# Splitting and reordering the first expert's row loads at the start of the expert phase

A Trainium2 kernel in raw Bass, reviewed for correctness before it was run.

## The reference

~~~python
import numpy as np
import jax
import jax.numpy as jnp
def _softmax(x, axis=-1):
    return jax.nn.softmax(x, axis=axis)
def _gelu(x):
    return jax.nn.gelu(x, approximate=True)
def _silu(x):
    return jax.nn.silu(x)
def _sigmoid(x):
    return jax.nn.sigmoid(x)
def _layernorm(x, axis=-1, eps=1e-05):
    m = jnp.mean(x, axis=axis, keepdims=True)
    v = jnp.var(x, axis=axis, keepdims=True)
    return (x - m) / jnp.sqrt(v + eps)
def _scatter_add(tgt, idx, src, axis=0):
    return tgt.at[idx].add(src)
def _segment_sum(src, seg, n):
    return jax.ops.segment_sum(src, seg, n)
kernel_name = 'mk_gps_d1_gnn_r8_bba2ab'
def setup_inputs(seed: int=0):
    np.random.seed(seed)
    _w = jnp.asarray
    def _rec_inputs():
        import jax
        import jax.numpy as jnp
        _gk = jax.random.key(seed)
        x = -0.0002117 + 1 * jax.random.normal(jax.random.fold_in(_gk, 1), (6250, 256), jnp.float32)
        src = jax.random.randint(jax.random.fold_in(_gk, 2), (200000,), 0, 6250, jnp.int32)
        dst = jax.random.randint(jax.random.fold_in(_gk, 3), (200000,), 0, 6250, jnp.int32)
        _o = jnp.argsort(dst, stable=True)
        src = src[_o]
        dst = dst[_o]
        return (x, src, dst)
    x, src, dst = _rec_inputs()
    def _L0_gnn_setup():
        import jax, jax.numpy as jnp
        import numpy as np
        N_NODES = 12500
        N_EDGES = 200000
        IN_FEATS = 256
        OUT_FEATS = 64
        NHEAD = 4
        ALPHA = 0.2
        key = jax.random.key(seed)
        k1, k2, k3, k4, k5, k6 = jax.random.split(key, 6)
        stdv_w = np.sqrt(6.0 / (IN_FEATS + OUT_FEATS * NHEAD))
        stdv_a = np.sqrt(6.0 / (NHEAD + OUT_FEATS))
        return {'x': jax.random.normal(k1, (N_NODES, IN_FEATS), dtype=jnp.float32), 'W': jax.random.uniform(k2, (IN_FEATS, OUT_FEATS * NHEAD), minval=-stdv_w, maxval=stdv_w, dtype=jnp.float32), 'a_l': jax.random.uniform(k3, (1, NHEAD, OUT_FEATS), minval=-stdv_a, maxval=stdv_a, dtype=jnp.float32), 'a_r': jax.random.uniform(k4, (1, NHEAD, OUT_FEATS), minval=-stdv_a, maxval=stdv_a, dtype=jnp.float32), 'row': jax.random.randint(k5, (N_EDGES,), 0, N_NODES, dtype=jnp.int32), 'col': jax.random.randint(k6, (N_EDGES,), 0, N_NODES, dtype=jnp.int32)}
    _L0_gnn_all = _L0_gnn_setup()
    _L0_gnn_in = {k: v for k, v in _L0_gnn_all.items() if k in ('W', 'a_l', 'a_r')}
    del _L0_gnn_all
    def _L0_mix_setup():
        import jax, jax.numpy as jnp
        import numpy as np
        HEADS = 8
        DIM_HEAD = 64
        EPS = 1e-05
        def _inst_norm_lastdim(t):
            mu = jnp.mean(t, axis=-1, keepdims=True)
            var = jnp.mean(jnp.square(t - mu), axis=-1, keepdims=True)
            return (t - mu) * jax.lax.rsqrt(var + EPS)
        key = jax.random.key(seed)
        k1, k2, k3, k4 = jax.random.split(key, 4)
        b, n, dim = (4, 1024, 256)
        inner = HEADS * DIM_HEAD
        x = jax.random.normal(k1, (b, n, dim), dtype=jnp.float32)
        Wqkv = jax.random.normal(k2, (3 * inner, dim), dtype=jnp.float32) * (1.0 / np.sqrt(dim))
        Wout = jax.random.normal(k3, (dim, inner), dtype=jnp.float32) * (1.0 / np.sqrt(inner))
        bout = jax.random.normal(k4, (dim,), dtype=jnp.float32) * 0.01
        return {'x': x, 'Wqkv': Wqkv, 'Wout': Wout, 'bout': bout}
    _L0_mix_all = _L0_mix_setup()
    _L0_mix_in = {k: v for k, v in _L0_mix_all.items() if k in ('Wqkv', 'Wout', 'bout')}
    del _L0_mix_all
    def _L0_ffn_setup():
        import math
        import jax, jax.numpy as jnp
        import numpy as np
        CAPACITY_FACTOR = 1.25
        key = jax.random.key(seed)
        ks = jax.random.split(key, 5)
        B, L, D, F, E = (8, 1024, 256, 1024, 8)
        h = jax.random.normal(ks[0], (B, L, D), dtype=jnp.float32)
        gate_w = jax.random.normal(ks[1], (D, E), dtype=jnp.float32) * 0.02
        gate_b = jnp.zeros((E,), dtype=jnp.float32)
        w1 = jax.random.normal(ks[2], (E, D, F), dtype=jnp.float32) * (1.0 / math.sqrt(D))
        b1 = jnp.zeros((E, F), dtype=jnp.float32)
        w2 = jax.random.normal(ks[3], (E, F, D), dtype=jnp.float32) * (1.0 / math.sqrt(F))
        b2 = jnp.zeros((E, D), dtype=jnp.float32)
        return {'h': h, 'gate_w': gate_w, 'gate_b': gate_b, 'w1': w1, 'b1': b1, 'w2': w2, 'b2': b2}
    _L0_ffn_all = _L0_ffn_setup()
    _L0_ffn_in = {k: v for k, v in _L0_ffn_all.items() if k in ('gate_w', 'gate_b', 'w1', 'b1', 'w2', 'b2')}
    del _L0_ffn_all
    return {'x': x, 'src': src, 'dst': dst, 'L0_gnn_W': _L0_gnn_in['W'], 'L0_gnn_a_l': _L0_gnn_in['a_l'], 'L0_gnn_a_r': _L0_gnn_in['a_r'], 'L0_mix_Wqkv': _L0_mix_in['Wqkv'], 'L0_mix_Wout': _L0_mix_in['Wout'], 'L0_mix_bout': _L0_mix_in['bout'], 'L0_ffn_gate_w': _L0_ffn_in['gate_w'], 'L0_ffn_gate_b': _L0_ffn_in['gate_b'], 'L0_ffn_w1': _L0_ffn_in['w1'], 'L0_ffn_b1': _L0_ffn_in['b1'], 'L0_ffn_w2': _L0_ffn_in['w2'], 'L0_ffn_b2': _L0_ffn_in['b2']}
def reference(x, src, dst, L0_gnn_W, L0_gnn_a_l, L0_gnn_a_r, L0_mix_Wqkv, L0_mix_Wout, L0_mix_bout, L0_ffn_gate_w, L0_ffn_gate_b, L0_ffn_w1, L0_ffn_b1, L0_ffn_w2, L0_ffn_b2):
    import jax
    import jax.numpy as jnp
    def _L0_gnn_ref(x, W, a_l, a_r, row, col):
        import jax, jax.numpy as jnp
        import numpy as np
        N_NODES = 12500
        N_EDGES = 200000
        IN_FEATS = 256
        OUT_FEATS = 64
        NHEAD = 4
        ALPHA = 0.2
        n = x.shape[0]
        h = (x @ W).reshape(n, NHEAD, OUT_FEATS)
        h = jnp.where(jnp.isnan(h), 0.0, h)
        h_l = (a_l * h).sum(-1)
        h_r = (a_r * h).sum(-1)
        e = h_l[row] + h_r[col]
        e = jnp.where(e > 0, e, ALPHA * e)
        m = jax.ops.segment_max(e, row, num_segments=n)
        m = jnp.where(jnp.isfinite(m), m, 0.0)
        ex = jnp.exp(e - m[row])
        denom = jax.ops.segment_sum(ex, row, num_segments=n)
        att = ex / (denom[row] + 1e-16)
        msg = att[:, :, None] * h[col]
        out = jax.ops.segment_sum(msg, row, num_segments=n)
        return out.reshape(n, NHEAD * OUT_FEATS)
    def _L0_mix_ref(x, Wqkv, Wout, bout):
        import jax, jax.numpy as jnp
        import numpy as np
        HEADS = 8
        DIM_HEAD = 64
        EPS = 1e-05
        def _inst_norm_lastdim(t):
            mu = jnp.mean(t, axis=-1, keepdims=True)
            var = jnp.mean(jnp.square(t - mu), axis=-1, keepdims=True)
            return (t - mu) * jax.lax.rsqrt(var + EPS)
        b, n, dim = x.shape
        qkv = jnp.einsum('bnc,fc->bnf', x, Wqkv)
        q, k, v = jnp.split(qkv, 3, axis=-1)
        def to_heads(t):
            return t.reshape(b, n, HEADS, DIM_HEAD).transpose(0, 2, 1, 3)
        q, k, v = (to_heads(q), to_heads(k), to_heads(v))
        k = _inst_norm_lastdim(k)
        v = _inst_norm_lastdim(v)
        dots = jnp.einsum('bhnd,bhne->bhde', k, v)
        out = jnp.einsum('bhnd,bhde->bhne', q, dots) / n
        out = out.transpose(0, 2, 1, 3).reshape(b, n, HEADS * DIM_HEAD)
        return jnp.einsum('bnf,cf->bnc', out, Wout) + bout
    def _L0_ffn_ref(h, gate_w, gate_b, w1, b1, w2, b2):
        import math
        import jax, jax.numpy as jnp
        import numpy as np
        CAPACITY_FACTOR = 1.25
        B, L, D = h.shape
        E = gate_w.shape[1]
        T = B * L
        C = max(1, math.ceil(CAPACITY_FACTOR * T / E))
        x = h.reshape(T, D)
        logits = x @ gate_w + gate_b
        probs = jax.nn.softmax(logits, axis=-1)
        idx = jnp.argmax(probs, axis=-1)
        prb = jnp.take_along_axis(probs, idx[:, None], axis=1)[:, 0]
        one_hot = jax.nn.one_hot(idx, E, dtype=jnp.float32)
        pos = (jnp.cumsum(one_hot, axis=0) * one_hot).sum(-1).astype(jnp.int32) - 1
        kept = pos < C
        pos_safe = jnp.where(kept, pos, C)
        buf = jnp.zeros((E, C, D), dtype=h.dtype).at[idx, pos_safe].set(x, mode='drop')
        hmid = jax.nn.relu(jnp.einsum('ecd,edf->ecf', buf, w1) + b1[:, None, :])
        ybuf = jnp.einsum('ecf,efd->ecd', hmid, w2) + b2[:, None, :]
        pos_g = jnp.minimum(pos, C - 1)
        y_tok = ybuf[idx, pos_g] * (prb * kept)[:, None]
        y = y_tok.reshape(B, L, D)
        y = jnp.nan_to_num(y, nan=0.0, posinf=10000.0, neginf=-10000.0)
        return y
    xn = _layernorm(x, axis=-1)
    x = x + _L0_gnn_ref(xn, L0_gnn_W, L0_gnn_a_l, L0_gnn_a_r, src, dst) + _L0_mix_ref(xn[None], L0_mix_Wqkv, L0_mix_Wout, L0_mix_bout)[0]
    x = x + _L0_ffn_ref(_layernorm(x, axis=-1)[None], L0_ffn_gate_w, L0_ffn_gate_b, L0_ffn_w1, L0_ffn_b1, L0_ffn_w2, L0_ffn_b2)[0]
    return x
_drawn_inputs = setup_inputs
def setup_inputs(seed=0):
    import zlib
    import numpy as np
    out = dict(_drawn_inputs(seed))
    spreads = {'L0_ffn_gate_b': (0.0, 0.1), 'L0_ffn_b1': (0.0, 0.727), 'L0_ffn_b2': (0.0, 0.516)}
    factors = {'L0_mix_bout': 4.528}
    for name, (base, spread) in spreads.items():
        noise = np.random.default_rng([zlib.crc32(name.encode()), seed]).standard_normal(out[name].shape)
        drawn = base * np.exp(spread * noise) if base else spread * noise
        out[name] = jnp.asarray(drawn.astype(out[name].dtype))
    for name, factor in factors.items():
        out[name] = (out[name] * factor).astype(out[name].dtype)
    return out
~~~

## The kernel before

This version passed the check below.

Parts that the change does not touch are left out, as marked.

~~~python
from contextlib import ExitStack
import concourse.bass as bass
from concourse import mybir
F32 = mybir.dt.float32
I32 = mybir.dt.int32
BF16 = mybir.dt.bfloat16
ALU = mybir.AluOpType
ACT = mybir.ActivationFunctionType
AX = mybir.AxisListType.X
RMAX = bass.bass_isa.ReduceOp.max
ds = bass.ds
P = 128
NODES, D, EDGES = 6250, 256, 200000
HEADS, HD = 4, 64
MH, INNER = 8, 512
EXPERTS, FF = 8, 1024
CAP = -(-5 * NODES // (4 * EXPERTS))
ALPHA, EPS = 0.2, 1e-5
NT = -(-NODES // P)
CT = 7
CH = NT // CT
LAST = NODES - (NT - 1) * P
KC = D // P
ROW = D + HEADS
DB = 13
KEY_ONE = 1 << 29
PAD_SRC = (1 << DB) - 1
LB = 11
COLS = 1 << LB
SHORT = EDGES // P
REST = EDGES - SHORT * P
GT, HT = 8, 4
GROUPS = -(-EDGES // (GT * P))
ET = GROUPS * GT
GB = (GT * P).bit_length() - 1
RING = 4
PASS = 4
HOTS = 4
STEPS = -(-(EDGES // (GT * P) + NT) // PASS) * PASS
AHEAD = STEPS + HOTS - NT - GROUPS
TB = 6
TILE_BEFORE, TILE_NEXT, TILE_AHEAD, GROUP_NEXT = 0, TB, 2 * TB, 3 * TB
PARTS = 3
KVT = NT + 1
KV_FIRST, KV_AFTER = 15, {1: 3, 3: 3, 5: 3, 7: 1}
MIXER_AFTER, MIX_AFTER = 7, {8: 3, 9: 8, 10: 4, 11: 7, 12: 3}
assert KV_FIRST + sum(KV_AFTER.values()) == sum(MIX_AFTER.values()) == KVT // 2
PRIME = 16
def setup_consts(nc, m):
    ctx = ExitStack()
    with ctx:
        made = ctx.enter_context(nc.semaphore("c_made"))
# ... lines 53 to 74 left out
def node_rows(nc, m, x, W, a_l, a_r, slots, src, dst, Wqkv):
    ctx = ExitStack()
    with ctx:
        sem = lambda n: ctx.enter_context(nc.semaphore(n))
        sb = lambda n, s, d=F32: ctx.enter_context(nc.sbuf_tensor(n, s, d))
        x_in = [sem(f"n_x{g}") for g in range(CH)]
        x_ready, w_in, a_in, padded, zeroed = sem("n_xready"), sem("n_w"), sem("n_a"), sem("n_pad"), sem("n_zero")
        filled, loaded = sem("n_fill"), sem("n_load")
        measured, var_ok, std_ok = sem("n_meas"), sem("n_var"), sem("n_std")
        xn_ok, xt_ok, xs_ok, timed, saved = (sem(f"n_{n}") for n in ("xn", "xt", "xs", "timed", "saved"))
# ... lines 85 to 101 left out
        psx, psh = m.ps[0:2], m.ps[2:4]
        zw = slots.shape[0] * D // P
        slots_flat = slots.rearrange("s d -> (s d)").rearrange("(p f) -> p f", p=P)
        MEASURES, NORMS, LINKS = 2, CT + 1, 4
        block = ctx.enter_context(nc.Block())
# ... lines 107 to 109 left out
        def _(sp):
# ... lines 111 to 123 left out
            for t, d in ((m.src_sb, src), (m.dst_sb, dst)):
                sp.dma_start(t[:, 0:SHORT], d[0:SHORT * P].rearrange("(p f) -> p f", p=P)).then_inc(loaded, 16)
                sp.dma_start(t[0:REST, SHORT:SHORT + 1],
                             d[SHORT * P:EDGES].rearrange("(p f) -> p f", f=1)).then_inc(loaded, 16)
            sp.dma_start(m.w_nat[:, :, :],
                         Wqkv[INNER:3 * INNER, :].rearrange("(j p) c -> p j c", p=P)).then_inc(loaded, 16)
            sp.wait_ge(padded, 1)
            sp.dma_start(x_all[0:LAST, (NT - 1) * D:NT * D], x[(NT - 1) * P:NODES, :]).then_inc(x_in[CH - 1], 16)
# ... lines 132 to 146 left out
            sp.wait_ge(zeroed, 32)
            sp.wait_ge(loaded, 80)
        @block.vector
        def _(dve):
# ... lines 151 to 290 left out
def edge_sort(nc, m, Wqkv, Wout, bout):
    ctx = ExitStack()
    with ctx:
        sem = lambda n: ctx.enter_context(nc.semaphore(n))
        sb = lambda n, s, d=F32: ctx.enter_context(nc.sbuf_tensor(n, s, d))
# ... lines 296 to 329 left out
        PAIRS = INNER // P
# ... lines 331 to 433 left out
        def _(dve):
# ... lines 435 to 530 left out
            code_v = code[:, :].rearrange("q (r c) -> q c r", c=COLS // P)
            rows = ET * P // COLS
            for q in range(4):
                dve.wait_ge(turned, 4 * (len(turns) - 1) + q + 1)
                last = nc.vector.tensor_copy(code_v[:, 4 * q:4 * q + 4, :].bitcast(F32),
                                             m.ps[q][:, :].rearrange("q (c r) -> q c r", r=P)[:, :, 0:rows])
            then(last)
            nc.vector.tensor_scalar(m.dst_of[:, :], code[:, :], PAD_SRC, None, ALU.bitwise_and)
# ... lines 539 to 553 left out
            then(nc.vector.tensor_reduce(tiles_begun[:, 2:4], begun[:, 1, :, 0:NT], AX, ALU.add))
            marks["rows"] = done[0]
            dve.wait_ge(turned, 4 * len(turns) + 2)
            nc.vector.memset(m.tile_at[:, 0:1], NT)
# ... lines 558 to 575 left out
        def _(pe):
# ... lines 577 to 664 left out
            nc.tensor.matmul(m.ps[4][:, 0:NT + 1], m.ones[:, :], belows[:, :], start=True,
                             stop=True).then_inc(turned, 1)
            pe.wait_ge(stage_done, marks["rows"])
            for c in range(4):
                last = nc.tensor.matmul(m.ps[5][0:1, c * P:(c + 1) * P], tiles_begun[:, c:c + 1], m.ident[:, :],
                                        start=True, stop=True)
            last.then_inc(turned, 1)
def attention_steps(nc, m):
    ctx = ExitStack()
    with ctx:
        sem = lambda n: ctx.enter_context(nc.semaphore(n))
        sb = lambda n, s, d=F32: ctx.enter_context(nc.sbuf_tensor(n, s, d))
# ... lines 677 to 679 left out
        arrived = sem("e_arrived")
        rows = sb("e_rows", [P, RING * GT * ROW])
        index = [sb(f"e_index{q}", [P, RING * GT], I32) for q in range(2)]
        rel_ok, hot_ok, turned_ok, back_ok, src_ok = (sem(f"e_{n}") for n in ("rel", "hot", "turned", "back", "src"))
# ... lines 684 to 704 left out
        def _(pool):
            ROUND = RING * GT
            def take_index(n, q):
                nc.gpsimd.tensor_copy(index[q][:, :], m.dst_of[:, ds(n * ROUND, ROUND)]).then_inc(index_ok, 1)
            def round_of(n, q, more):
                for s in range(RING):
# ... lines 711 to 718 left out
                    for t in range(GT):
                        at = (s * GT + t) * ROW
                        nc.gpsimd.indirect_dma_start(
                            out=rows[:, at:at + ROW], out_offset=None, in_=m.table,
                            in_offset=bass.IndirectOffsetOnAxis(ap=index[q][:, s * GT + t:s * GT + t + 1], axis=0),
                        ).then_inc(landed[s], 16)
# ... lines 725 to 732 left out
        def _(dve):
# ... lines 734 to 763 left out
            def rows_of(i):
                dve.wait_ge(arrived, i + 1)
                slot = (i & (RING - 1)) * (GT * ROW)
                return rows[:, ds(slot, GT * ROW)].rearrange("p (t c) -> p t c", c=ROW)
            def messages(n, part, buf):
                dve.wait_ge(exp_ok, done(n))
# ... lines 770 to 866 left out
def sum_and_route(nc, m, gate_w, gate_b, w1, w2, slots):
    ctx = ExitStack()
    with ctx:
        sem = lambda n: ctx.enter_context(nc.semaphore(n))
        sb = lambda n, s, d=F32: ctx.enter_context(nc.sbuf_tensor(n, s, d))
        w_in, early = sem("m_win"), sem("m_early")
        g_w = sb("m_gw", [P, KC, EXPERTS])
        g_row = sb("m_grow", [1, EXPERTS])
# ... lines 875 to 894 left out
        SUMS, PICKS, PLACES = 6, 6, 10
# ... lines 896 to 900 left out
        def _(sp):
            sp.dma_start(g_w[:, :, :], gate_w.rearrange("(k p) e -> p k e", p=P)).then_inc(w_in, 16)
            sp.dma_start(g_row[:, :], gate_b.rearrange("(a n) -> a n", a=1)).then_inc(w_in, 16)
            for q in range(2):
                load_expert(sp, m, w1, w2, q, q, early)
            sp.sem_inc(gone, PRIME)
            with sp.Fori(0, CH // 2) as pair:
                for q in range(2):
                    sp.wait_ge(sent[q], (pair + 1) * (16 * CT))
                    sp.sem_inc(gone, 1)
            sp.wait_ge(early, 64)
        @block.tensor
        def _(pe):
# ... lines 914 to 935 left out
                nc.tensor.matmul(upto[:, :, :], m.tri[:, :], pick[:, :, :], start=True, stop=False)
                for t in range(1, CT):
                    nc.tensor.matmul(upto[:, t:CT, :], m.ones[:, :], pick[:, 0:CT - t, :], start=False, stop=False)
                nc.tensor.matmul(upto[:, :, :], m.ident[:, :], carry[:, :].unsqueeze(1).to_broadcast([P, CT, EXPERTS]),
                                 start=False, stop=True)
                nc.tensor.matmul(whole[:, :, :], m.ones[:, :], pick[:, :, :], start=True,
                                 stop=True).then_inc(count_ok, 1)
            chunks(pe, chunk)
        @block.scalar
        def _(act):
            for s in (std_ok, xts_ok, exp_ok):
                act.sem_inc(s, PRIME)
            def deviations(g):
                act.wait_ge(var_ok, done(g))
                nc.scalar.activation(std[:, :], var[:, :], ACT.Sqrt).then_inc(std_ok, 1)
            def chunk(g, q, more):
                for t in range(CT):
                    act.wait_ge(xt_ok, g * CT + (PRIME + t + 1))
                    act.wait_ge(lg_ok, done(g - 1))
                    nc.scalar.activation(xts[:, t, :], m.ps[2 + t % 2][:, 0:D], ACT.Copy).then_inc(xts_ok, 1)
                if more:
                    deviations(g + 1)
                act.wait_ge(pick_ok, done(g, PICKS))
                act.wait_ge(place_ok, done(g - 1, PLACES))
                nc.scalar.activation(excess[:, :, :], wide[:, :, :], ACT.Exp).then_inc(exp_ok, 1)
            deviations(0)
            chunks(act, chunk)
        @block.vector
        def _(dve):
            for s in (sum_ok, var_ok, xn_ok, pick_ok, place_ok):
                dve.sem_inc(s, PRIME)
            wide3 = lambda a: a[:, :].unsqueeze(2).to_broadcast([P, CT, EXPERTS])
            order3 = order[:, :].unsqueeze(1).to_broadcast([P, CT, EXPERTS])
            def stage(semaphore, g, per):
                count = [0]
                def then(ins):
                    ins.then_inc(semaphore, 1)
                    count[0] += 1
                    dve.wait_ge(semaphore, g * per + (PRIME + count[0]))
                return then
            def sums(g):
                then = stage(sum_ok, g, SUMS)
                acc = m.acc[:, ds(g * CT * ROW, CT * ROW)].rearrange("p (t c) -> p t c", c=ROW)
                then(nc.vector.tensor_scalar(den[:, :, :], acc[:, :, D:ROW], 1e-37, None, ALU.max))
                then(nc.vector.reciprocal(den[:, :, :], den[:, :, :]))
                then(nc.vector.tensor_tensor(acc[:, :, 0:D].rearrange("p t (h d) -> p t h d", h=HEADS),
                                             acc[:, :, 0:D].rearrange("p t (h d) -> p t h d", h=HEADS),
                                             den[:, :, :].unsqueeze(3).to_broadcast([P, CT, HEADS, HD]), ALU.mult))
                then(nc.vector.tensor_tensor(acc[:, :, 0:D], acc[:, :, 0:D],
                                             m.xt_all[:, ds(g * CT * D, CT * D)].rearrange("p (t c) -> p t c", c=D),
                                             ALU.add))
                dve.sem_inc(m.held, 1)
                for t in range(CT):
                    last = nc.vector.bn_stats(stats[:, t, :], m.acc[:, ds((g * CT + t) * ROW, D)])
                then(last)
                dve.sem_inc(m.held, 1)
                for t in range(CT):
                    last = nc.vector.bn_aggr(mv[:, t, :], stats[:, t, :])
                then(last)
                nc.vector.tensor_scalar(var[:, :], mv[:, :, 1], EPS, None, ALU.add).then_inc(var_ok, 1)
            def norm(g, q):
                dve.wait_ge(std_ok, done(g))
                nc.vector.reciprocal(rstd[:, :], std[:, :]).then_inc(xn_ok, 1)
                dve.wait_ge(xn_ok, g * (CT + 1) + (PRIME + 1))
                dve.wait_ge(gone, done(g - 2))
                for t in range(CT):
                    nc.vector.tensor_scalar(xn[q][:, t, :], m.acc[:, ds((g * CT + t) * ROW, D)], mv[:, t, 0:1],
                                            rstd[:, t:t + 1], ALU.subtract, ALU.mult).then_inc(xn_ok, 1)
            def picks(g, q, last=False):
                then = stage(pick_ok, g, PICKS)
                dve.wait_ge(lg_ok, done(g))
                then(nc.vector.tensor_reduce(peak[:, :], lg[q], AX, ALU.max))
                then(nc.vector.tensor_tensor(high[:, :, :], lg[q], wide3(peak), ALU.is_equal))
                then(nc.vector.tensor_tensor(high[:, :, :], high[:, :, :], order3, ALU.mult))
                then(nc.vector.tensor_reduce(first[:, :], high[:, :, :], AX, ALU.max))
                then(nc.vector.tensor_tensor(wide[:, :, :], lg[q], wide3(peak), ALU.subtract))
                if not last:
                    then(nc.vector.tensor_tensor(pick[:, :, :], order3, wide3(first), ALU.is_equal))
                else:
                    nc.vector.tensor_tensor(pick[:, 0:CT - 1, :], order3[:, 0:CT - 1, :],
                                            wide3(first)[:, 0:CT - 1, :], ALU.is_equal)
                    then(nc.vector.scalar_tensor_tensor(
                        out=pick[:, CT - 1, :], in0=order[:, :], scalar=first[:, CT - 1:CT],
                        in1=real[:, 0:1].to_broadcast([P, EXPERTS]), op0=ALU.is_equal, op1=ALU.mult))
            def places(g, q, last=False):
                then = stage(place_ok, g, PLACES)
                at = ds(g * CT, CT)
                dve.wait_ge(exp_ok, done(g))
                then(nc.vector.tensor_reduce(prob[:, :], excess[:, :, :], AX, ALU.add))
                nc.vector.reciprocal(prob[:, :], prob[:, :])
                dve.wait_ge(count_ok, done(g))
                nc.vector.tensor_reduce(tot[:, :], whole.rearrange("p t e -> p e t"), AX, ALU.add)
                then(nc.vector.tensor_tensor(counted[:, :, :], upto, pick[:, :, :], ALU.mult))
                nc.vector.tensor_tensor(carry[:, :], carry[:, :], tot[:, :], ALU.add)
                then(nc.vector.tensor_reduce(pos[:, :], counted[:, :, :], AX, ALU.add))
                if not last:
                    then(nc.vector.tensor_scalar(kept[:, :], pos[:, :], float(CAP), None, ALU.is_le))
                else:
                    nc.vector.tensor_scalar(seat[:, :], pos[:, :], 1.0, None, ALU.is_ge)
                    then(nc.vector.tensor_scalar(kept[:, :], pos[:, :], float(CAP), None, ALU.is_le))
                    nc.vector.tensor_tensor(kept[:, :], kept[:, :], seat[:, :], ALU.mult).then_inc(sum_ok, 1)
                    dve.wait_ge(sum_ok, CH * SUMS + PRIME + 1)
                nc.vector.tensor_scalar(base[:, :], first[:, :], float(-CAP), float(CAP * EXPERTS - 1) + 1e6, ALU.mult,
                                        ALU.add)
                nc.vector.tensor_scalar(seat[:, :], pos[:, :], float(CAP), 1.0, ALU.min, ALU.max)
                then(nc.vector.tensor_tensor(m.weight[:, at], prob[:, :], kept[:, :], ALU.mult))
                then(nc.vector.scalar_tensor_tensor(out=base[:, :], in0=kept[:, :], scalar=-1e6, in1=base[:, :],
                                                    op0=ALU.mult, op1=ALU.add))
                then(nc.vector.tensor_tensor(idx[q][:, :], base[:, :], pos[:, :], ALU.add))
                then(nc.vector.scalar_tensor_tensor(out=seat[:, :], in0=first[:, :], scalar=float(-CAP), in1=seat[:, :],
                                                    op0=ALU.mult, op1=ALU.add))
                then(nc.vector.tensor_scalar(seat[:, :], seat[:, :], float(CAP * EXPERTS - 1), None, ALU.add))
                dve.sem_inc(m.held, 1)
                then(nc.vector.tensor_copy(m.from_slot[:, at], seat[:, :]))
            nc.vector.memset(carry[:, :], 0.0)
            nc.vector.tensor_scalar(order[:, :], m.iota[:, 0:EXPERTS], -1.0, float(EXPERTS), ALU.mult, ALU.add)
            nc.vector.tensor_scalar(real[:, :], m.lane[:, :], float(LAST), None, ALU.is_lt)
            sums(0)
            norm(0, 0)
            with dve.Fori(0, CH // 2) as pair:
                for q in range(2):
                    g = pair * 2 + q
                    sums(g + 1)
                    picks(g, q)
                    norm(g + 1, 1 - q)
                    places(g, q)
            picks(CH - 1, 0, last=True)
            places(CH - 1, 0, last=True)
        @block.gpsimd
        def _(pool):
            def chunk(g, q, more):
                pool.wait_ge(place_ok, done(g, PLACES))
                pool.sem_inc(m.held, 1)
                for t in range(CT):
                    nc.gpsimd.indirect_dma_start(
                        out=slots, out_offset=bass.IndirectOffsetOnAxis(ap=idx[q][:, t:t + 1], axis=0),
                        in_=xn[q][:, t, :], in_offset=None, bounds_check=EXPERTS * CAP - 1,
                        oob_is_err=False).then_inc(sent[q], 16)
            chunks(pool, chunk)
            for q in range(2):
                pool.wait_ge(sent[q], 16 * CT * ((CH + 1 - q) // 2))
def load_expert(sp, m, w1, w2, e, q, loaded):
    sp.dma_start(m.w1_sb[q][:, :, :], w1[ds(e, 1), :, :].rearrange("e (k p) f -> p (e k) f", p=P)).then_inc(loaded, 16)
    sp.dma_start(m.w2_sb[q][:, :, :], w2[ds(e, 1), :, :].rearrange("e (f p) d -> p (e f) d", p=P)).then_inc(loaded, 16)
def experts(nc, m, slots, w1, b1, w2, b2, results):
    ctx = ExitStack()
    with ctx:
        sem = lambda n: ctx.enter_context(nc.semaphore(n))
        sb = lambda n, s, d=F32: ctx.enter_context(nc.sbuf_tensor(n, s, d))
        ST = -(-CAP // P)
        FULL = CAP // P
        TAIL = CAP - FULL * P
        FT = FF // P
        size = lambda j: P if j < FULL else TAIL
        halves = [(0, 512), (512, CAP - 512)]
        b_in, b_turned, b_ok = sem("f_bin"), sem("f_bturn"), sem("f_bok")
        loaded = [sem(f"f_load{q}") for q in range(2)]
        stored = [sem(f"f_store{q}") for q in range(2)]
        turned, turned_ok, mid, mid_ok, y_ok, y_out = (sem(f"f_{n}") for n in
                                                       ("turn", "turnok", "mid", "midok", "y", "yout"))
        b1_nat = sb("f_b1n", [EXPERTS * FT, P])
        b1_t = sb("f_b1t", [P, EXPERTS * FT])
        b2_row = sb("f_b2", [1, EXPERTS * D])
        rows, y_sb = ([m.xt_all[:, at * ST * D:(at + 1) * ST * D].rearrange("p (j d) -> p j d", d=D)
                       for at in places] for places in ((0, 1), (2, 3)))
        rows_t = [sb(f"f_rowst{q}", [P, KC, CAP]) for q in range(2)]
        hidden = sb("f_hidden", [P, FT, CAP])
        PAIRS = EXPERTS // 2
        MIDS = 2 * FT
        block = ctx.enter_context(nc.Block())
        @block.sync
        def _(sp):
            def load_rows(e, q):
                sp.dma_start(rows[q][:, 0:FULL, :], slots[ds(e * CAP, FULL * P), :].rearrange(
                    "(j p) d -> p j d", p=P)).then_inc(loaded[q], 16)
                sp.dma_start(rows[q][0:TAIL, FULL, :], slots[ds(e * CAP + FULL * P, TAIL), :]).then_inc(loaded[q], 16)
            def store(e, q):
                sp.wait_ge(y_out, e * ST + (PRIME + ST))
                sp.dma_start(results[ds(e * CAP, FULL * P), :].rearrange("(j p) d -> p j d", p=P),
                             y_sb[q][:, 0:FULL, :]).then_inc(stored[q], 16)
                sp.dma_start(results[ds(e * CAP + FULL * P, TAIL), :],
                             y_sb[q][0:TAIL, FULL, :]).then_inc(stored[q], 16)
            for q in range(2):
                sp.sem_inc(stored[q], PRIME)
                sp.sem_inc(loaded[q], 32)
                load_rows(q, q)
            sp.dma_start(b1_nat[:, :], b1.rearrange("e (f p) -> (e f) p", p=P)).then_inc(b_in, 16)
            sp.dma_start(b2_row[:, :], b2.rearrange("e d -> (e d)").rearrange("(a n) -> a n", a=1)).then_inc(b_in, 16)
            with sp.Fori(0, PAIRS - 1) as pair:
                for q in range(2):
                    e = pair * 2 + q
                    sp.wait_ge(y_ok, e * ST + (PRIME + ST))
                    load_rows(e + 2, q)
                    load_expert(sp, m, w1, w2, e + 2, q, loaded[q])
                    store(e, q)
            for q in range(2):
                store(EXPERTS - 2 + q, q)
            for q in range(2):
                sp.wait_ge(stored[q], PRIME + 32 * PAIRS)
        @block.tensor
        def _(pe):
            pe.sem_inc(y_ok, PRIME)
            def turn(e, q, j):
                pe.wait_ge(turned_ok, e * ST + (PRIME + j - 1))
                n = size(j)
                for k in range(KC):
                    last = nc.tensor.transpose(m.ps[j % 2][:, k * P:k * P + n], rows[q][0:n, j, k * P:(k + 1) * P],
                                               m.ident[0:n, 0:n])
                last.then_inc(turned, 1)
            def expert(pair, q, turn_next):
                e = pair * 2 + q
                pe.wait_ge(turned_ok, e * ST + (PRIME + ST))
                for s, (at, w) in enumerate(halves):
                    for f in range(FT):
                        n = s * FT + f
                        pe.wait_ge(mid_ok, e * MIDS + (PRIME + n - 3))
                        for k in range(KC):
                            last = nc.tensor.matmul(m.ps[2 + n % 4][:, 0:w], m.w1_sb[q][:, k, f * P:(f + 1) * P],
                                                    rows_t[q][:, k, at:at + w], start=k == 0, stop=k == KC - 1)
                        last.then_inc(mid, 1)
                if turn_next:
                    pe.wait_ge(loaded[1 - q], (pair + q) * 64 + 64)
                for j in range(ST):
                    n = size(j)
                    if turn_next:
                        turn(e + 1, 1 - q, j)
                    pe.wait_ge(mid_ok, e * MIDS + (PRIME + (FT if (j + 1) * P <= halves[0][1] else MIDS)))
                    pe.wait_ge(y_out, e * ST + (PRIME + j - 1))
                    for f in range(FT):
                        nc.tensor.matmul(m.ps[6 + j % 2][0:n, 0:D], hidden[:, f, j * P:j * P + n],
                                         m.w2_sb[q][:, f, :], start=f == 0, stop=False)
                    nc.tensor.matmul(m.ps[6 + j % 2][0:n, 0:D], m.ones[0:1, 0:n], b2_row[0:1, ds(e * D, D)],
                                     start=False, stop=True).then_inc(y_ok, 1)
            pe.wait_ge(b_in, 32)
            nc.tensor.transpose(m.ps[2][:, 0:EXPERTS * FT], b1_nat[:, :],
                                m.ident[0:EXPERTS * FT, 0:EXPERTS * FT]).then_inc(b_turned, 1)
            pe.wait_ge(loaded[0], 64)
            for j in range(ST):
                turn(0, 0, j)
            pe.wait_ge(b_ok, 1)
            with pe.Fori(0, PAIRS - 1) as pair:
                expert(pair, 0, True)
                expert(pair, 1, True)
            expert(PAIRS - 1, 0, True)
            expert(PAIRS - 1, 1, False)
        @block.scalar
        def _(act):
            act.sem_inc(mid_ok, PRIME)
            act.wait_ge(b_turned, 1)
            nc.scalar.activation(b1_t[:, :], m.ps[2][:, 0:EXPERTS * FT], ACT.Copy).then_inc(b_ok, 1)
            act.wait_ge(b_ok, 1)
            with act.Fori(0, EXPERTS) as e:
                act.wait_ge(y_ok, e * ST + PRIME)
                for s, (at, w) in enumerate(halves):
                    for f in range(FT):
                        n = s * FT + f
                        act.wait_ge(mid, e * MIDS + (n + 1))
                        act.sem_inc(m.held, 1)
                        nc.scalar.activation(hidden[:, f, at:at + w], m.ps[2 + n % 4][:, 0:w], ACT.Relu,
                                             bias=b1_t[:, ds(e * FT + f, 1)]).then_inc(mid_ok, 1)
        @block.vector
        def _(dve):
            for s in (turned_ok, y_out):
                dve.sem_inc(s, PRIME)
            def take_turned(e, q, j):
                n = size(j)
                dve.wait_ge(turned, e * ST + (j + 1))
                nc.vector.tensor_copy(rows_t[q][:, :, j * P:j * P + n],
                                      m.ps[j % 2][:, 0:KC * P].rearrange("p (k s) -> p k s", k=KC)[:, :, 0:n]
                                      ).then_inc(turned_ok, 1)
            def expert(pair, q, turn_next):
                e = pair * 2 + q
                dve.wait_ge(stored[q], pair * 32 + PRIME)
                for j in range(ST):
                    n = size(j)
                    if turn_next:
                        take_turned(e + 1, 1 - q, j)
                    dve.wait_ge(y_ok, e * ST + (PRIME + j + 1))
                    nc.vector.tensor_copy(y_sb[q][0:n, j, :], m.ps[6 + j % 2][0:n, 0:D]).then_inc(y_out, 1)
            for j in range(ST):
                take_turned(0, 0, j)
            with dve.Fori(0, PAIRS - 1) as pair:
                expert(pair, 0, True)
                expert(pair, 1, True)
            expert(PAIRS - 1, 0, True)
            expert(PAIRS - 1, 1, False)
def combine(nc, m, results, out):
    ctx = ExitStack()
    with ctx:
        sem = lambda n: ctx.enter_context(nc.semaphore(n))
        sb = lambda n, s, d=F32: ctx.enter_context(nc.sbuf_tensor(n, s, d))
        FMAX = 3.4028234e38
        landed = [[sem(f"o_land{q}{t}") for t in range(CT)] for q in range(2)]
        idx_ok, weighed, link_v, added, left = (sem(f"o_{n}") for n in ("idx", "weighed", "link", "added", "left"))
        idx = [sb(f"o_idx{q}", [P, CT], I32) for q in range(2)]
        y = [sb(f"o_y{q}", [P, CT, D]) for q in range(2)]
        safe = sb("o_safe", [P, CT, D])
        below = sb("o_below", [P, CT, D])
        finite = sb("o_finite", [P, CT, D], I32)
        block = ctx.enter_context(nc.Block())
        @block.gpsimd
        def _(pool):
            for g in range(CH):
                q = g % 2
                if g >= 2:
                    pool.wait_ge(added, g - 1)
                nc.gpsimd.tensor_copy(idx[q][:, :], m.from_slot[:, g * CT:(g + 1) * CT]).then_inc(idx_ok, 1)
                pool.wait_ge(idx_ok, g + 1)
                for t in range(CT):
                    nc.gpsimd.indirect_dma_start(
                        out=y[q][:, t, :], out_offset=None, in_=results,
                        in_offset=bass.IndirectOffsetOnAxis(ap=idx[q][:, t:t + 1], axis=0)).then_inc(landed[q][t], 16)
        @block.scalar
        def _(act):
            for g in range(CH):
                for t in range(CT):
                    act.wait_ge(landed[g % 2][t], (g // 2 + 1) * 16)
                    nc.scalar.activation(y[g % 2][:, t, :], y[g % 2][:, t, :], ACT.Copy,
                                         scale=m.weight[:, g * CT + t:g * CT + t + 1]).then_inc(weighed, 1)
        @block.vector
        def _(dve):
            LINKS = 3
            for g in range(CH):
                q = g % 2
                dve.wait_ge(weighed, (g + 1) * CT)
                nc.vector.tensor_scalar(finite[:, :, :], y[q][:, :, :], 0.0, 0.0, ALU.mult, ALU.is_equal)
                nc.vector.tensor_scalar(safe[:, :, :], y[q][:, :, :], FMAX, 1e4, ALU.is_gt, ALU.mult)
                nc.vector.tensor_scalar(below[:, :, :], y[q][:, :, :], -FMAX, -1e4, ALU.is_lt,
                                        ALU.mult).then_inc(link_v, 1)
                dve.wait_ge(link_v, g * LINKS + 1)
                nc.vector.tensor_tensor(safe[:, :, :], safe[:, :, :], below[:, :, :], ALU.add).then_inc(link_v, 1)
                dve.wait_ge(link_v, g * LINKS + 2)
                nc.vector.copy_predicated(safe[:, :, :], finite[:, :, :], y[q][:, :, :]).then_inc(link_v, 1)
                dve.wait_ge(link_v, g * LINKS + 3)
                x = m.x_sum[:, g * CT:(g + 1) * CT, 0:D]
                nc.vector.tensor_tensor(x, x, safe[:, :, :], ALU.add).then_inc(added, 1)
                dve.wait_ge(added, g + 1)
        @block.sync
        def _(sp):
            rows = out[0:(NT - 1) * P, :].rearrange("(t p) c -> p t c", p=P)
            for g in range(CH):
                n = CT if g < CH - 1 else CT - 1
                sp.wait_ge(added, g + 1)
                sp.dma_start(rows[:, g * CT:g * CT + n, :],
                             m.x_sum[:, g * CT:g * CT + n, 0:D]
                             ).then_inc(left, 16)
            sp.dma_start(out[(NT - 1) * P:NODES, :], m.x_sum[0:LAST, NT - 1, 0:D]).then_inc(left, 16)
            sp.wait_ge(left, 16 * (CH + 1))
class Memory:
    def __init__(self, nc, ctx):
        def sb(n, s, d=F32):
            return ctx.enter_context(nc.sbuf_tensor(n, s, d))
        self.ident = sb("ident", [P, P])
        self.ones = sb("ones", [P, P])
        self.tri = sb("tri", [P, P])
        self.zeros = sb("zeros", [P, INNER])
        self.lane = sb("lane", [P, 1], I32)
        self.iota = sb("iota", [P, P])
        self.iota_row = sb("iota_row", [1, STEPS + HOTS])
        self.acc = sb("acc", [P, (NT + 1) * ROW])
        self.x_all = self.acc[:, 0:(NT + 1) * D]
        self.x_sum = self.acc[:, 0:NT * ROW].rearrange("p (t c) -> p t c", c=ROW)
        self.hlr = sb("hlr", [P, (NT + 1) * 2 * HEADS])
        self.src_parts = sb("src_parts", [P, (NT + 1) * 2 * HEADS * PARTS], BF16)
        self.group_at = sb("group_at", [1, STEPS + HOTS + 1], I32)
        self.tile_at = sb("tile_at", [1, STEPS + HOTS + 1], I32)
        self.plan = sb("plan", [1, STEPS], I32)
        self.needed = sb("needed", [1, GROUPS], I32)
        self.weight = sb("weight", [P, NT])
        self.from_slot = sb("from_slot", [P, NT], I32)
        self.ps = [ctx.enter_context(nc.psum_tensor(f"ps{i}", [P, 512], F32)) for i in range(8)]
        self.held = ctx.enter_context(nc.semaphore("held"))
def gps_layer(nc, x, src, dst, W, a_l, a_r, Wqkv, Wout, bout, gate_w, gate_b, w1, b1, w2, b2, out):
    table = nc.dram_tensor("node_table", [NT * P, ROW], F32).ap()
    slots = nc.dram_tensor("expert_slots", [EXPERTS * CAP, D], F32).ap()
    results = nc.dram_tensor("expert_results", [EXPERTS * CAP, D], F32).ap()
    ctx = ExitStack()
    with ctx:
        m = Memory(nc, ctx)
        m.table = table
        with nc.sbuf_tensor("xt_all", [P, (NT + 2) * D], F32) as m.xt_all:
            with nc.sbuf_tensor("src_of", [P, ET + (AHEAD + 1) * GT], F32) as m.src_of, \
                    nc.sbuf_tensor("dst_of", [P, ET], I32) as m.dst_of:
                with nc.sbuf_tensor("keys0", [P, COLS], F32) as keys0, \
                        nc.sbuf_tensor("keys1", [P, COLS], F32) as keys1, \
                        nc.sbuf_tensor("dst_in", [P, COLS], I32) as m.dst_sb, \
                        nc.sbuf_tensor("w_kv_nat", [P, 2 * INNER // P, D], F32) as m.w_nat:
                    m.keys, m.src_sb = [keys0, keys1], keys1[:, :].bitcast(I32)
                    setup_consts(nc, m)
                    node_rows(nc, m, x, W, a_l, a_r, slots, src, dst, Wqkv)
                    edge_sort(nc, m, Wqkv, Wout, bout)
                attention_steps(nc, m)
            with nc.sbuf_tensor("w1_a", [P, KC, FF], F32) as w1_a, nc.sbuf_tensor("w1_b", [P, KC, FF], F32) as w1_b, \
                    nc.sbuf_tensor("w2_a", [P, FF // P, D], F32) as w2_a, \
                    nc.sbuf_tensor("w2_b", [P, FF // P, D], F32) as w2_b:
                m.w1_sb, m.w2_sb = (w1_a, w1_b), (w2_a, w2_b)
                sum_and_route(nc, m, gate_w, gate_b, w1, w2, slots)
                experts(nc, m, slots, w1, b1, w2, b2, results)
        combine(nc, m, results, out)
_INS = ["x", "src", "dst", "L0_gnn_W", "L0_gnn_a_l", "L0_gnn_a_r", "L0_mix_Wqkv", "L0_mix_Wout", "L0_mix_bout",
        "L0_ffn_gate_w", "L0_ffn_gate_b", "L0_ffn_w1", "L0_ffn_b1", "L0_ffn_w2", "L0_ffn_b2"]
def kernel(**inputs):
# ... lines 1338 to 1343 left out
    for name in _INS:
        a = _np.ascontiguousarray(inputs[name])
        arrays[f"in_{name}"] = a
        args.append(nc.dram_tensor(f"in_{name}", a.shape, _mybir.dt.from_np(a.dtype), kind="ExternalInput").ap())
    out = nc.dram_tensor("out_x", (NODES, D), F32, kind="ExternalOutput").ap()
# ... lines 1349 to 1352 left out
~~~

## The change

The first transposes of the expert phase should start sooner. The bias rows are requested first. Expert 0's slot rows then arrive in two parts: tiles 0 to 3 on a semaphore of their own, and the remaining tiles on the usual load semaphore. TensorE begins turning the first four tiles when the early part lands and waits for the rest only at tile 4. Expert 1's rows follow, and the steady loop is unchanged.

~~~diff
--- before.py
+++ after.py
@@ -1087,9 +1087,10 @@
         TAIL = CAP - FULL * P
         FT = FF // P
         size = lambda j: P if j < FULL else TAIL
         halves = [(0, 512), (512, CAP - 512)]
-        b_in, b_turned, b_ok = sem("f_bin"), sem("f_bturn"), sem("f_bok")
+        b_in, b_turned, b_ok, early = sem("f_bin"), sem("f_bturn"), sem("f_bok"), sem("f_early")
+        HALF = 4
         loaded = [sem(f"f_load{q}") for q in range(2)]
         stored = [sem(f"f_store{q}") for q in range(2)]
         turned, turned_ok, mid, mid_ok, y_ok, y_out = (sem(f"f_{n}") for n in
                                                        ("turn", "turnok", "mid", "midok", "y", "yout"))
@@ -1117,11 +1118,16 @@
                              y_sb[q][0:TAIL, FULL, :]).then_inc(stored[q], 16)
             for q in range(2):
                 sp.sem_inc(stored[q], PRIME)
                 sp.sem_inc(loaded[q], 32)
-                load_rows(q, q)
             sp.dma_start(b1_nat[:, :], b1.rearrange("e (f p) -> (e f) p", p=P)).then_inc(b_in, 16)
             sp.dma_start(b2_row[:, :], b2.rearrange("e d -> (e d)").rearrange("(a n) -> a n", a=1)).then_inc(b_in, 16)
+            sp.dma_start(rows[0][:, 0:HALF, :], slots[0:HALF * P, :].rearrange("(j p) d -> p j d", p=P)
+                         ).then_inc(early, 16)
+            sp.dma_start(rows[0][:, HALF:FULL, :],
+                         slots[HALF * P:FULL * P, :].rearrange("(j p) d -> p j d", p=P)).then_inc(loaded[0], 16)
+            sp.dma_start(rows[0][0:TAIL, FULL, :], slots[FULL * P:CAP, :]).then_inc(loaded[0], 16)
+            load_rows(1, 1)
             with sp.Fori(0, PAIRS - 1) as pair:
                 for q in range(2):
                     e = pair * 2 + q
                     sp.wait_ge(y_ok, e * ST + (PRIME + ST))
@@ -1168,10 +1174,12 @@
                                      start=False, stop=True).then_inc(y_ok, 1)
             pe.wait_ge(b_in, 32)
             nc.tensor.transpose(m.ps[2][:, 0:EXPERTS * FT], b1_nat[:, :],
                                 m.ident[0:EXPERTS * FT, 0:EXPERTS * FT]).then_inc(b_turned, 1)
-            pe.wait_ge(loaded[0], 64)
+            pe.wait_ge(early, 16)
             for j in range(ST):
+                if j == HALF:
+                    pe.wait_ge(loaded[0], 64)
                 turn(0, 0, j)
             pe.wait_ge(b_ok, 1)
             with pe.Fori(0, PAIRS - 1) as pair:
                 expert(pair, 0, True)
~~~

## The check

The check is the build for the chip, then a run in the instruction-level simulator with its race detector on. The run must end, and the outputs must be finite and agree with the reference within bounds. The ways it can end:

A. it passes
B. a data race: two accesses to the same memory (SBUF, PSUM or DRAM) that nothing orders, a PSUM bank conflict among them
C. a semaphore race: a wait that different increments can meet, or an increment or clear that is not ordered with a wait and can change what the wait sees
D. deadlock or hang: instructions wait on each other for ever, whether the build finds the cycle, the simulator stops, or the run times out
E. NaN or inf turns up in an output or on the way
F. wrong values: finite, but they differ from the reference by more than the check allows
G. a read of memory that was never written or still holds another tile's data, or an access out of bounds
H. the build refuses the kernel: no space, an operand or instruction that the hardware rules do not allow, or a check of the builder such as low-precision accumulation
I. the chip stops the program with an error

## The review, before the run

Sizes: `CAP` is 977, so `ST` = 8, `FULL` = 7 and `TAIL` = 81. `HALF` = 4 splits the seven full tiles into 4 and 3.

**Coverage of `rows[0]`.**
- The first DMA writes `rows[0][:, 0:4, :]` from slots 0–511.
- The second writes `rows[0][:, 4:7, :]` from slots 512–895.
- The third writes `rows[0][0:81, 7, :]` from slots 896–976.
- Together these are the bytes that `load_rows(0, 0)` wrote, in the same `(j p) d -> p j d` layout. Source and destination shapes are [128,4,256], [128,3,256] and [81,256]. There is no gap, and the destinations are disjoint.
- `turn` reads only `rows[q][0:n, j, ...]` with n = 81 at j = 7, so the unwritten partitions of the tail tile stay unread.

**Read after load.** TensorE waits `pe.wait_ge(early, 16)` before j = 0..3, which read only tiles 0–3. At `j == HALF` it waits `loaded[0]` ≥ 64 before tiles 4–7. The tile index where the wait sits equals the index where the DMA splits.

**Counts on `loaded[0]`.** This is the place that deserves the least trust, because one of the transfers now signals elsewhere.
- The SP engine adds 32 by `sem_inc`, and the two remaining DMAs add 16 each. The total is 64, the same as before.
- The wait for 64 therefore needs every increment, and no partial DMA count can meet it.
- In the loop, rows and weights for e+2 add 32 + 32. The q = 1 wait `(pair + q) * 64 + 64` asks for 128, 192 and 256, which match.
- The loop's first increment of `loaded[0]` comes after `y_ok` reaches PRIME + 8. TensorE produces that only after it has passed the wait for 64, so later increments cannot satisfy the earlier wait.

**Counts on `loaded[1]`.** 32 by `sem_inc` plus 32 from `load_rows(1, 1)` gives 64. The first q = 0 wait is 64, so nothing changes.

**`early`.** It is a fresh semaphore `f_early` with one DMA, one increment of 16 and one wait. It is distinct from `m_early`, which belongs to the routing function. `HALF` and `early` are local names and shadow nothing used in this function. One more semaphore is small against the 256 on the core, of which some are reserved.

**Reuse of `rows[0]`.** `load_rows(2, 0)` waits for all eight `y_ok` of expert 0. Those matmuls follow every `turn(0, 0, j)` in TensorE order. Both DMA groups are ordered before those turns, one through `early` and the other through `loaded[0]`. Write-after-write and write-after-read on both parts are closed.

**`xt_all` against the routing phase.** VectorE reads `xt_all` in `sums` in the preceding block. The block boundary that ordered the old DMAs orders these. The scatter into `slots` is drained by `pool.wait_ge(sent[q], ...)` at the end of that block.

**Bias loads.** `b1_nat` and `b2_row` are issued earlier, and `b_in` ≥ 32 still needs both. The SP engine waits for nothing before issuing them, so TensorE's order of `b_in`, then `early`, then `loaded[0]` cannot form a cycle.

**PSUM.**
- `turn` still alternates banks 0 and 1 with `turned_ok` ≥ PRIME + j − 1, which requires tile j−2 to have been copied out.
- Bank 2 is guarded by `b_ok` before any expert matmul uses it.
- VectorE still takes eight turned tiles in the prologue, matching the eight `turned` increments.

**Completion at block end.** Every new DMA is waited for by TensorE inside the block, so nothing is left in flight.

**Numerics.** The same data and the same operations run, and only the order of DMA issue differs. The slots are zeroed earlier, so unused seats are finite as before.

**Build rules.** The new access patterns have three dims with the partition as dim 0. They are float32 on both sides, so there is no cast on the SP queue. The slices are static.

Chances: A 96%, B 1%, C 1%, D 0.5%, E 0.2%, F 0.4%, G 0.3%, H 0.5%, I 0.1%.

Forecast: A

## The result

The version passed the check.

## Which parts matter

Each of these was run through the same check:

- the change without its part at lines 1121 to 1124 (from `load_rows(q, q)`) of the kernel before: deadlocked ("DeadlockException: Deadlock detected! / simulate(): machine quiescent with 13 timeline(s) still parked — deadlock: /   core 0 I-5627: parked on SemWait { wait: SyncWait { sync_type: semaphore, id: 188, ant_name: Some("f_early"), wait_mode: sem_ge_imm, wait_value: Some(16), wait_reg: None }, receive_overhead_ns: 12 }")
- the change without its part at lines 1172 to 1174 (from `pe.wait_ge(loaded[0], 64)`) of the kernel before: passed the check

## Why

With `CAP` = 977 there are 7 full tiles and a tail of 81 rows, so `ST` is 8.

**The new semaphore.** In code order the SP section comes first. It issues the DMA of tiles 0–3 with `.then_inc(early, 16)`. The TensorE section comes later and stops at `pe.wait_ge(early, 16)` before its first `turn`. That one DMA is the only source of `f_early`, and 16 is its full increment.

The run without the SP part shows the pairing. The old `load_rows(q, q)` stays, nothing increments `f_early`, and the simulator reports an instruction parked on `f_early` with `wait_value: Some(16)`. No engine holds that value back; no instruction can ever supply it. By the code, the SP loop is then stuck too, because its `sp.wait_ge(y_ok, ...)` needs TensorE to go on. The message as printed names only the `f_early` wait among the 13 parked timelines.

**The old semaphore.** `sp.sem_inc(loaded[q], 32)` stays. The transfers of tiles 4–6 and of the tail add 16 each, so `loaded[0]` still reaches 64. The three loop trips add 64 each, giving 128, 192 and 256. These are the values that `pe.wait_ge(loaded[1 - q], (pair + q) * 64 + 64)` asks for at q = 1.

Had the early DMA signalled `loaded[0]` as well, the sum would be 80. A wait for 64 could then pass with 16 increments still missing (not run). Had the 32 been dropped, the sum would stop at 32 and the wait for 64 would never end (not run).

**The split point.** Both sides use `HALF`: the DMA covers `0:HALF`, and TensorE waits `if j == HALF:`. A wait one tile later would leave tile 4 read with nothing ordering it after its load (not run).

**Bytes and reuse.** The three transfers cover slots 0–511, 512–895 and 896–976 once each, into disjoint parts of `rows[0]`. Row j·128 + p goes to partition p of tile j, as before. The next write of `rows[0]` is `load_rows(e + 2, q)`. It comes after `y_ok` reaches PRIME + 8, which TensorE gives only after all eight turns of expert 0.

**The run without the TensorE part.** That version waits only for `loaded[0]` ≥ 64 before all eight turns, and nobody waits for `f_early`. It passed. So the check passes without `pe.wait_ge(early, 16)` when every turn waits for 64; that does not make the variant correct on a chip. With the actual change, tiles 0–3 are read before that wait, and `early` is the only order the code gives them.

**What is not settled.**
- Why the variant passed is not shown. The simulator may finish DMAs of one queue in order, or its race detector may accept that order.
- A version that reads tiles 0–3 with neither wait was not run.
- No timing is shown, so whether the first turns start sooner is open.

## On a chip

A pass in the simulator does not show how the three transfers into `rows[0]` finish on a chip; the Trainium skill's "DMA: Bandwidth & Descriptors" page says DMAs on one queue need not complete in issue order and gives the full completion count as the ordering to rely on. The change waits for each full count (16 on `early`, 64 on `loaded[0]`) before the reads, so by the code it does not lean on queue order; the variant without the TensorE part would lean on it.

## The review in hindsight

The forecast was right. The deciding step was the count on the semaphore that lost part of its load (it had two DMAs before and has two after): "The SP engine adds 32 by `sem_inc`, and the two remaining DMAs add 16 each. The total is 64, the same as before." It was followed by the loop values 128, 192 and 256. The review then showed that later increments cannot meet the first wait, since the loop's loads come after `y_ok` reaches PRIME + 8.

The second deciding step matched the split to the wait: "The tile index where the wait sits equals the index where the DMA splits." Its line on `early` ("one DMA, one increment of 16 and one wait") is the pairing whose absence deadlocked in the run without the SP part.

It named `loaded[0]` as the place that deserved the least trust. Neither run with a part left out makes that sum come up short. No flaw that bears on the result shows in the review; its remark that the new access patterns have three dims does not fit the tail transfer, whose shape it gives itself as [81,256].

## What to carry to other kernels

When one transfer of a group moves to a semaphore of its own, recount both: the new wait needs an increment that exists, and the old wait must still equal the sum of what remains, apart from later increments that cannot come before that wait. A wait added without its increment parks the engine, as the run without the SP part shows. A variant that passes with a completion wait removed does not show that the wait is unnecessary on a chip: the Trainium skill's page "DMA: Bandwidth & Descriptors" tells a reader of DMA data to rely on the full semaphore count, not on sharing a queue.
